# A change to a kernel

A Trainium2 kernel in raw Bass. Each change is traced through the code before it is run; then its result is given, and at the end why.

## The inputs

From the reference program:

~~~python
kernel_name = 'mk_cond_seq_d1_seqx_r2_1c16f7'
~~~

The reference program's inputs, by name, type and shape:

~~~text
x: float32 [16, 512, 512]
condB_gatescore: float32 [16]
L0_cond_Wq: float32 [512, 512]
L0_cond_bq: float32 [512]
L0_cond_Wk: float32 [512, 512]
L0_cond_bk: float32 [512]
L0_cond_Wv: float32 [512, 512]
L0_cond_bv: float32 [512]
L0_cond_Wo: float32 [512, 512]
L0_cond_bo: float32 [512]
L0_cond_W1: float32 [512, 2048]
L0_cond_b1: float32 [2048]
L0_cond_W2: float32 [2048, 512]
L0_cond_b2: float32 [512]
L0_cond_gamma1: float32 [512]
L0_cond_beta1: float32 [512]
L0_cond_gamma2: float32 [512]
L0_cond_beta2: float32 [512]
~~~

## The kernel

This version passes the check below. Parts that the changes do not touch are left out, as marked.

~~~python
from contextlib import ExitStack
import concourse.bass as bass
from concourse import mybir
ALU = mybir.AluOpType
ACT = mybir.ActivationFunctionType
AX_X = mybir.AxisListType.X
F32 = mybir.dt.float32
F16 = mybir.dt.float16
BF16 = mybir.dt.bfloat16
P = 128
T, C, NH, FF = 512, 512, 16, 2048
DH = C // NH
TT = T // P
DK = C // P
FJ = FF // P
# ... lines 16 to 18 left out
NORM_TO = 1024.0
TINY = 1e-12
# ... lines 21 to 66 stand in the diff
    out_rows = out.rearrange("b (t p) c -> b t p c", p=P)
    def column(v):
# ... lines 69 to 71 left out
    with ExitStack() as ctx:
        def sb(name, shape, dt=F32):
            return ctx.enter_context(nc.sbuf_tensor(name, shape, dt))
        def bank(name):
            return ctx.enter_context(nc.psum_tensor(name, [P, 512], F32))
        def sem(name):
            return ctx.enter_context(nc.semaphore(name))
# ... lines 79 to 87 left out
        w1_stage = w_stage.rearrange("p (k n) -> p k n", k=DK)
# ... lines 89 to 95 left out
        base = sb("base", [P, TT, C])
        probs = sb("probs", [P, 2, 512])
        pt_hi, pt_lo = sb("pt_hi", [P, 3, 512], F16), sb("pt_lo", [P, 3, 512], F16)
        ctx_rows = sb("ctx_rows", [P, C])
        ctx_hi, ctx_lo = sb("ctx_hi", [P, DK, P], F16), sb("ctx_lo", [P, DK, P], F16)
        att = sb("att", [P, C])
        xn = sb("xn", [P, 2, C])
        x1 = sb("x1", [P, C])
        out_sb = sb("out_sb", [P, C])
        bo_row, b2_row = sb("bo_row", [P, C]), sb("b2_row", [P, C])
        mask = sb("mask", [P, P], BF16)
        ident_b = sb("ident_b", [P, P], BF16)
        ident = sb("ident", [P, P])
        ones = out_sb[:, 0:P]
# ... lines 110 to 115 left out
        gate_now, gate_before = sb("gate_now", [P, 1]), sb("gate_before", [P, 1])
        gam1, bet1 = sb("gam1", [P, DK]), sb("bet1", [P, DK])
        gam2, bet2 = sb("gam2", [P, DK]), sb("bet2", [P, DK])
        b_qkv, b_1 = sb("b_qkv", [P, 3, DK]), sb("b_1", [P, FJ])
# ... lines 120 to 122 left out
        stat, pw, scale = sb("stat", [P, 6]), sb("pw", [P, 6]), sb("scale", [P, 6])
        c_half, c_eps = sb("c_half", [P, 6]), sb("c_eps", [P, 1])
        pad = sb("pad", [P, 1])
        gs = sb("gs", [P, 4, DK])
        exp_scale, exp_wide, log_p = sb("exp_scale", [P, 1]), sb("exp_wide", [P, TT]), sb("log_p", [P, TT])
        co, cf, inv_s1, prod = sb("co", [P, 1]), sb("cf", [P, 1]), sb("inv_s1", [P, 1]), sb("prod", [P, 3])
        score_ps = [bank("score0"), bank("score1")]
# ... lines 130 to 135 stand in the diff
        consts_made = sem("consts_made")
        squared = sem("squared")
        biased = sem("biased")
        stat_part = sem("stat_part")
        summed = sem("summed")
        stat_ready, powered = sem("stat_ready"), sem("powered")
        scaled = sem("scaled")
        chain = sem("chain")
        high_split, low_split = sem("high_split"), sem("low_split")
        bv_ready, bo_filled = sem("bv_ready"), sem("bo_filled")
        x_in = [sem("x_in0"), sem("x_in1")]
        res_in = [sem("res_in0"), sem("res_in1")]
# ... lines 148 to 154 stand in the diff
        exp_done, valued = sem("exp_done"), sem("valued")
        ctx_aux, ctx_ready = sem("ctx_aux"), sem("ctx_ready")
        wo_filled, att_ready = sem("wo_filled"), sem("att_ready")
        x1_ready, attb_ready, base_ready = sem("x1_ready"), sem("attb_ready"), sem("base_ready")
# ... lines 159 to 164 stand in the diff
        SPLITS = 3 * DK + 1
        @block.sync
        def _(sp):
            def stack_parts(i):
                for m, kinds in enumerate(((0, 0, 1), (0, 1, 0))):
                    sp.wait_ge(qkv_low, QKV * i + DK * (m + 1))
                    for part, kind in enumerate(kinds):
                        for j in range(HPT):
# ... lines 173 to 180 stand in the diff
                sp.dma_start(out_rows[f, t], out_sb[:]).then_inc(stored, 16)
            def iteration(i, nxt):
# ... lines 183 to 185 left out
                for t in range(TT):
                    store_out(i - 1, t)
                    sp.dma_start(base[:, t], x_rows[i, t]).then_inc(res_in[t % 2], 16)
                    if t < 2:
                        load_x(i, nxt, t + 2)
            for m, w in enumerate((wq, wk, wv, wo)):
# ... lines 192 to 198 stand in the diff
            load_x(0, 1, 2)
            sp.wait_ge(low_split, SPLITS + DK)
            sp.dma_start(w2_stage, w2.rearrange("(j p) c -> p j c", p=P)).then_inc(w2_in, 16)
            load_x(0, 1, 3)
            with sp.Fori(1, B - 1) as i:
                iteration(i, i + 1)
# ... lines 205 to 211 stand in the diff
            pool.memset(c_eps[:], EPS).then_inc(consts_made, 1)
            pool.memset(ones, 1.0).then_inc(consts_made, 1)
            pool.memset(ident[:], 0.0).then_inc(consts_made, 1)
# ... lines 215 to 223 left out
            def inverse_std(n, which):
                pool.wait_ge(row_stats, n)
                pool.tensor_tensor(veps[:, which:which + 1], mv[:, which, 1:2], c_eps[:],
                                   ALU.add).then_inc(row_veps, 1)
                pool.wait_ge(row_veps, n)
                pool.tensor_tensor(rstd[:, which:which + 1], veps[:, which:which + 1], c_half[:, 0:1],
                                   ALU.pow).then_inc(row_rstd, 1)
            def residual(i, t, first):
                pool.wait_ge(att_ready, TT * i + t + 1)
                if not first:
                    pool.wait_ge(res_in[t % 2], 16 * (TT // 2 * (i - 1) + t // 2 + 1))
                pool.tensor_tensor(x1[:], base[:, t], att[:], ALU.add).then_inc(x1_ready, 1)
                pool.wait_ge(x1_ready, TT * i + t + 1)
                pool.tensor_tensor(att[:], att[:], b2_row[:], ALU.add).then_inc(attb_ready, 1)
            def negate(i, g):
                heads = GROUPS[g][2]
                pool.wait_ge(maxed, NG * i + g + 1)
                pool.tensor_tensor(umax[:, g % 2, 0:heads], log_p[:, 0:heads], rmax[:, g % 2, 0:heads],
                                   ALU.subtract).then_inc(shifted, 1)
# ... lines 243 to 248 stand in the diff
                    pool.wait_ge(scaled, 1)
                negate(i, 0)
                for s in range(STEPS):
                    if s + 1 < NG:
                        negate(i, s + 1)
                    if first and s in (SETUP_1 + 2, SETUP_2 + 5):
                        k = 4 if s == SETUP_1 + 2 else 5
                        pool.wait_ge(stat_ready, k - 2)
                        pool.tensor_tensor(pw[:, k:k + 1], stat[:, k:k + 1], c_half[:, 0:1],
                                           ALU.pow).then_inc(powered, 1)
                    if s in W_EVAC:
                        residual(i, W_EVAC[s], first)
# ... lines 261 to 289 stand in the diff
                    act.wait_ge(qkv_filled, QKV * i + j + 1)
                    if m < 2:
                        act.activation(qk_parts[:, m, 0, n], dense_ps[j % 2][:], ACT.Identity,
# ... lines 293 to 313 stand in the diff
                    e = act.activation(probs[:, g % 2, a * width:(a + 1) * width],
                                       score_ps[g % 2][:, a * width:(a + 1) * width], ACT.Exp,
                                       bias=nmax[:, g % 2, a:a + 1], scale=exp_scale[:],
                                       accum_out=sums[:, qt % 2, h0 + a:h0 + a + 1])
                e.then_inc(exp_done, 1)
            def attention(i, first):
                for s in range(STEPS):
# ... lines 321 to 328 stand in the diff
                            act.wait_ge(w1_in, 16)
                            for k in range(DK):
                                act.activation(w1_hi[:, k], w1_stage[:, k], ACT.Square, scale=gam2[:, k:k + 1],
# ... lines 332 to 351 left out
            for m, v in enumerate((bq, bk, bv)):
                act.dma_start(b_qkv[:, m], column(v), allow_slow_non_contiguous=True).then_inc(cols_in, 16)
            act.dma_start(bo_row[:], row(bo)).then_inc(cols_in, 16)
# ... lines 355 to 362 stand in the diff
                for k in range(DK):
                    act.activation(w_hi[:, m, k], qkvo_stage[:, m, k], ACT.Square, scale=gam1[:, k:k + 1],
# ... lines 365 to 373 left out
            act.activation(w_hi[:, 3], qkvo_stage[:, 3], ACT.Copy, scale=scale[:, 3:4]).then_inc(high_split, 1)
            project(0, True)
            attention(0, True)
            with act.Fori(1, B) as i:
# ... lines 378 to 415 stand in the diff
                            if m < 2:
                                a, b = ws[:, m, k, n * P:(n + 1) * P], zs[:, k]
                            else:
                                a, b = zs[:, k, n * P:(n + 1) * P], ws[:, m, k]
# ... lines 420 to 438 stand in the diff
                            last = pe.matmul(ps[:], ws[:, k, j * P:(j + 1) * P], hs[:, k],
                                             start=(k == 0 and n == 0), stop=(k == DK - 1 and n == 2))
# ... lines 441 to 473 stand in the diff
                qt, h0, heads = GROUPS[g]
                width = (qt + 1) * P
                if g == 0:
                    pe.wait_ge(stacked, 16 * STACK_DMAS * (i + 1))
                if g >= 2 or not first:
                    pe.wait_ge(exp_done, NG * i + g - 1)
                for a in range(heads):
                    dt, j = divmod(h0 + a, HPT)
                    pe.matmul(score_ps[g % 2][:, a * width:(a + 1) * width],
                              stacks[0:PARTS * DH, 0, j, dt, qt * P:(qt + 1) * P],
                              stacks[0:PARTS * DH, 1, j, dt, 0:width], start=True, stop=False,
                              skip_group_check=True)
                    last = pe.matmul(score_ps[g % 2][:, a * width + qt * P:(a + 1) * width], ident_b[:], mask[:],
                                     start=False, stop=True, skip_group_check=True)
# ... lines 488 to 494 stand in the diff
                    cols = slice((h0 + a) * DH, (h0 + a + 1) * DH)
                    for kt in range(qt + 1):
                        b = slice((a * (qt + 1) + kt) * P, (a * (qt + 1) + kt + 1) * P)
                        for n, (ps, vs) in enumerate(((pt_hi, v_hi), (pt_hi, v_lo), (pt_lo, v_hi))):
                            last = pe.matmul(value_ps[qt % 2][:, cols], ps[:, g % 3, b], vs[:, kt, cols],
                                             start=(g == FIRST[qt] and a == 0 and kt == 0 and n == 0),
                                             stop=(g == LAST[qt] and a == heads - 1 and kt == qt and n == 2),
                                             skip_group_check=True)
                if g == LAST[qt]:
                    last.then_inc(valued, 1)
# ... lines 505 to 548 stand in the diff
                for n in range(DK):
                    for k in range(DK):
                        last = pe.matmul(dense_ps[0][:, m * DK + n:m * DK + n + 1],
# ... lines 552 to 558 left out
            for k in range(DK):
                last = pe.matmul(dense_ps[0][:], bv_wide[:, k], qkvo_stage[:, 3, k], start=(k == 0),
# ... lines 561 to 563 left out
            project(0, True)
            attention(0, True)
            with pe.Fori(1, B) as i:
# ... lines 567 to 573 stand in the diff
                    feed_2(B - 1, t, n)
        @block.vector
        def _(dve):
            steps = [0]
            def link(ins):
# ... lines 579 to 597 stand in the diff
                dve.memset(pad[:], 0.0)
                dve.bn_aggr(mv[:, which], st6[:, which]).then_inc(row_stats, 1)
            def norm(n, which, dst, rows, ready):
                dve.wait_ge(row_rstd, n)
                dve.tensor_scalar(dst, rows, mv[:, which, 0:1], rstd[:, which:which + 1], ALU.subtract,
                                  ALU.mult).then_inc(ready, 1)
            def project(i, first):
                for j in range(QKV):
                    m, n = j // DK, j % DK
                    dve.wait_ge(qkv_high, QKV * i + j + 1)
                    if m < 2:
                        dve.scalar_tensor_tensor(qk_parts[:, m, 1, n], dense_ps[j % 2][:], bs_qk[:, m, n:n + 1],
                                                 qk_parts[:, m, 0, n], ALU.add, ALU.subtract).then_inc(qkv_low, 1)
# ... lines 611 to 620 stand in the diff
                    dve.tensor_scalar(g_hi[:, j], probs[:, j % 2], scale[:, 4:5], None,
                                      ALU.mult).then_inc(g_high, 1)
                    dve.wait_ge(g_high, FJ * f + j + 1)
                    dve.scalar_tensor_tensor(g_lo[:, j], probs[:, j % 2], scale[:, 4:5], g_hi[:, j],
                                             ALU.mult, ALU.subtract).then_inc(g_low, 1)
            def maxima(i, g):
                qt, h0, heads = GROUPS[g]
                width = (qt + 1) * P
                ps = score_ps[g % 2][:, 0:heads * width].rearrange("p (a k) -> p a k", a=heads)
                dve.wait_ge(scored, NG * i + g + 1)
                dve.tensor_reduce(rmax[:, g % 2, 0:heads], ps, AX_X, ALU.max).then_inc(maxed, 1)
            def context(i, qt):
                dve.wait_ge(valued, TT * i + qt + 1)
                dve.wait_ge(exp_done, NG * i + LAST[qt] + 1)
                dve.reciprocal(rsums[:], sums[:, qt % 2]).then_inc(ctx_aux, 1)
                dve.wait_ge(ctx_aux, TT * i + qt + 1)
# ... lines 637 to 645 stand in the diff
                dve.scalar_tensor_tensor(base[:, t], att[:], gate_now[:], base[:, t], ALU.mult,
                                         ALU.add).then_inc(base_ready, 1)
# ... lines 648 to 661 stand in the diff
                    link(dve.tensor_reduce(red[:, 1, 0:1], sq_f[:, 0], AX_X, ALU.add))
                    dve.scalar_tensor_tensor(stat[:, 4:5], red[:, 0, 0:1], 1.0 / C, red[:, 1, 0:1], ALU.mult,
                                             ALU.add).then_inc(stat_part, 1)
                if s == SETUP_2 + 4:
                    dve.wait_ge(squared, SPLITS + 2 * DK)
                    dve.tensor_reduce(stat[:, 5:6], sq_f[:, 1], AX_X, ALU.add).then_inc(stat_part, 1)
# ... lines 668 to 674 stand in the diff
                    if k == 4:
# ... lines 676 to 681 stand in the diff
                        dve.tensor_scalar(gates_f[:], gates[:], cf[:], None, ALU.mult).then_inc(scaled, 1)
# ... lines 683 to 687 left out
                if SETUP_2 + 6 <= s < SETUP_2 + 6 + DK:
                    k = s - SETUP_2 - 6
                    dve.wait_ge(high_split, SPLITS + DK + k + 1)
                    rows = slice(4 * k, 4 * k + 4)
                    dve.scalar_tensor_tensor(w2_lo[:, rows], w2_stage[:, rows], scale[:, 5:6], w2_hi[:, rows],
                                             ALU.mult, ALU.subtract).then_inc(low_split, 1)
# ... lines 694 to 714 stand in the diff
                        if kind == "h2":
                            dve.wait_ge(x1_ready, TT * i + t + 1)
                            row_statistics(n, 1, x1[:])
# ... lines 718 to 720 left out
                    if s - 2 in W_EVAC:
                        t = W_EVAC[s - 2]
                        norm(taken["h2", t], 1, x1[:], x1[:], h2_ready)
                        base_rows(i, t)
                    if s + 1 in Z_T:
                        t = Z_T[s + 1]
# ... lines 727 to 754 stand in the diff
            link(dve.tensor_tensor(b_qkv[:].rearrange("p m k -> p (m k)"), b_qkv[:].rearrange("p m k -> p (m k)"),
                                   dense_ps[0][:, 0:3 * DK], ALU.add))
# ... lines 757 to 789 left out
            dve.scalar_tensor_tensor(w_lo[:, 3], qkvo_stage[:, 3], scale[:, 3:4], w_hi[:, 3], ALU.mult,
                                     ALU.subtract).then_inc(low_split, 1)
            dve.tensor_copy(gate_now[:], gates[:, 0:1]).then_inc(gate_set, 1)
            dve.wait_ge(gate_set, 1)
            dve.wait_ge(scaled, 1)
# ... lines 795 to 812 stand in the diff
_W = "L0_cond_"
_INS = ["x", "condB_gatescore"] + [_W + n for n in ("Wq", "bq", "Wk", "bk", "Wv", "bv", "Wo", "bo", "W1", "b1", "W2",
                                                   "b2", "gamma1", "beta1", "gamma2", "beta2")]
def kernel(**inputs):
# ... lines 817 to 821 left out
    for name in _INS:
        a = np.ascontiguousarray(inputs[name])
        arrays["in_" + name] = a
        args.append(nc.dram_tensor("in_" + name, a.shape, mybir.dt.from_np(a.dtype), kind="ExternalInput").ap())
    shape = inputs["x"].shape
    args.append(nc.dram_tensor("out_0", shape, F32, kind="ExternalOutput").ap())
# ... lines 828 to 830 left out
~~~

## The check

Each version is built for the chip and then run in the instruction-level simulator with its race detector on. The run must end, and the outputs must be finite and agree with the reference within bounds. A version can fail by a data race, a semaphore race, a deadlock, NaN or inf, wrong values, a read of memory that it has not written, or a refusal by the build. The simulator fills memory that was never written with NaN and refuses most reads of bytes that still belong to an earlier tile.

## Change 1, to the kernel above

~~~diff
--- before.py
+++ after.py
@@ -21,46 +21,52 @@
 LOG_P = 6.931471805599453
 MASKED = -1e30
 COLS, CONSTS = 11, 9
-H2_AT = 5
 GROUPS = [(qt, h0, max(1, TT // (qt + 1) if qt < 2 else 1))
           for qt in range(TT) for h0 in range(0, NH, max(1, TT // (qt + 1) if qt < 2 else 1))]
 NG = len(GROUPS)
 FIRST = [min(g for g, x in enumerate(GROUPS) if x[0] == qt) for qt in range(TT)]
 LAST = [max(g for g, x in enumerate(GROUPS) if x[0] == qt) for qt in range(TT)]
-STEPS = NG + 5
+STEPS = NG + 3
+TAIL_CTX, TAIL_W, TAIL_ROWS, TAIL_H2 = 0, 2, 3, 6
 F_MMS, W_MMS = 3 * FJ, 3 * DK
-DENSE = [(kind, t, n) for t in range(TT) for kind, m in (("F", F_MMS), ("W", W_MMS)) for n in range(m)
-         if (kind, t) != ("W", TT - 1)]
-QUOTA = [5] * 28 + [4] * 17 + [6, 6, 6, 2]
-assert sum(QUOTA) == len(DENSE) and len(QUOTA) == STEPS
-CUT = [sum(QUOTA[:s]) for s in range(STEPS + 1)]
+QUOTA = [10, 8, 6] + [5] * (LAST[2] - 2) + [4] * (LAST[3] - LAST[2]) + [5, 5, 5]
+assert sum(QUOTA) == TT * F_MMS + (TT - 1) * W_MMS and len(QUOTA) == STEPS
+CTX_EVAC = {LAST[qt] + 4: qt for qt in range(TT)}
+W_AT = {LAST[qt] + 7: qt for qt in range(TT - 1)}
+FILLERS = []
+_f = [("F", t, n) for t in range(TT) for n in range(F_MMS)]
+_w = []
+for _s in range(STEPS):
+    if _s in W_AT:
+        _w += [("W", W_AT[_s], n) for n in range(W_MMS)]
+    _n = min(len(_w), QUOTA[_s])
+    FILLERS.append(_w[:_n] + _f[:QUOTA[_s] - _n])
+    _w, _f = _w[_n:], _f[QUOTA[_s] - _n:]
+assert not _w and not _f
 def step_of(kind, t):
-    at = max(n for n, x in enumerate(DENSE) if x[:2] == (kind, t))
-    return max(s for s in range(STEPS) if CUT[s] <= at)
-CTX_EVAC = {LAST[qt] + 4: qt for qt in range(TT)}
-Z_T = {5: 0, 13: 1, 24: 2, 36: 3}
+    return max(s for s in range(STEPS) if any(x[:2] == (kind, t) for x in FILLERS[s]))
+Z_T = {5: 0, 14: 1, 22: 2, 30: 3}
 F_EVAC = {step_of("F", t) + 1: t for t in range(TT)}
 W_EVAC = {step_of("W", t) + 1: t for t in range(TT - 1)}
-OTHERS = [[] for _ in range(STEPS)]
-for _s in range(STEPS):
-    if _s - 1 in CTX_EVAC:
-        OTHERS[_s].append(("ctx", CTX_EVAC[_s - 1]))
-    if _s in Z_T:
-        OTHERS[_s].append(("z", Z_T[_s]))
+W_DONE = [sum(e < s for e in W_EVAC) for s in range(STEPS)]
+_W_STEPS = [s for s in range(STEPS) if any(x[0] == "W" for x in FILLERS[s])]
+SIDE = [[] for _ in range(STEPS)]
+for _s, _t in list(CTX_EVAC.items())[:TT - 1]:
+    SIDE[_s + 1].append(("ctx", _t))
+for _s, _t in Z_T.items():
+    SIDE[_s].append(("z", _t))
 for _s, _t in W_EVAC.items():
-    OTHERS[next(s for s in range(_s + 4, STEPS) if not OTHERS[s])].append(("h2", _t))
-assert max(map(len, OTHERS)) == 1
+    SIDE[next(s for s in range(_s + 4, STEPS) if not SIDE[s] and s not in _W_STEPS)].append(("h2", _t))
+assert max(map(len, SIDE)) == 1 and not any(SIDE[s] for s in _W_STEPS)
+CTX_TURN = {t: s for s in range(STEPS) for kind, t in SIDE[s] if kind == "ctx"}
+W_START = {t: s for s, t in W_AT.items()}
 ROWS_AT = [[("h2", W_EVAC.get(s - 1))] * (s - 1 in W_EVAC) + [("z", Z_T.get(s + 2))] * (s + 2 in Z_T)
            for s in range(STEPS)]
 SETUP_1, SETUP_2 = 10, 28
-_ORDER = [job for s in range(STEPS) for job in [("p", s - 1)] * (1 <= s <= NG) + OTHERS[s]]
-PLACE = {("h2", TT - 1): 0} | {job: n + 1 for n, job in enumerate(_ORDER)}
-PER_T = 1 + len(_ORDER)
-assert PER_T % 2 == 0 and len(F_EVAC) == TT and max(F_EVAC) < STEPS + 1
-def ring(i, job):
-    return PER_T * i + (TT - 1) + PLACE[job]
-def slot(job):
-    return (TT - 1 + PLACE[job]) % 2
+_ORDER = [("ctx", TT - 1), ("h2", TT - 1)] + [job for jobs in SIDE for job in jobs]
+assert _ORDER[-1] == ("h2", TT - 2)
+def side(i, job):
+    return len(_ORDER) * i + (TT - 2) + _ORDER.index(job)
 def build(nc, x, gate, wq, bq, wk, bk, wv, bv, wo, bo, w1, b1, w2, b2, gamma1, beta1, gamma2, beta2, out):
     B = x.shape[0]
     x_rows = x.rearrange("b (t p) c -> b t p c", p=P)
@@ -130,6 +136,7 @@
         trans_ps = [bank("trans0"), bank("trans1")]
         value_ps = [bank("value0"), bank("value1")]
         dense_ps = [bank("dense0"), bank("dense1")]
+        side_ps, ff_ps = dense_ps
         cols_in, x_first = sem("cols_in"), sem("x_first")
         w_in = [sem(f"w_in{m}") for m in range(4)]
         w1_in, w2_in = sem("w1_in"), sem("w2_in")
@@ -148,7 +155,8 @@
         row_aux, row_stats = sem("row_aux"), sem("row_stats")
         row_veps, row_rstd = sem("row_veps"), sem("row_rstd")
         z_ready, h2_ready = sem("z_ready"), sem("h2_ready")
-        t_filled, t_high, t_low = sem("t_filled"), sem("t_high"), sem("t_low")
+        side_filled, side_high, side_low = sem("side_filled"), sem("side_high"), sem("side_low")
+        p_filled, p_high, p_low = sem("p_filled"), sem("p_high"), sem("p_low")
         qkv_filled, qkv_high, qkv_low = sem("qkv_filled"), sem("qkv_high"), sem("qkv_low")
         stacked = sem("stacked")
         scored, maxed, shifted, neg_ready = sem("scored"), sem("maxed"), sem("shifted"), sem("neg_ready")
@@ -159,6 +167,8 @@
         gate_set = sem("gate_set")
         f1_filled, gelu_done, g_high, g_low = sem("f1_filled"), sem("gelu_done"), sem("g_high"), sem("g_low")
         f2_filled, out_ready, stored = sem("f2_filled"), sem("out_ready"), sem("stored")
+        def hidden_bank(j):
+            return trans_ps[1] if j == FJ - 1 else dense_ps[j % 2]
         block = ctx.enter_context(nc.Block())
         STACK_DMAS = 2 * PARTS * HPT
         QKV = 3 * DK
@@ -173,8 +183,8 @@
                             sp.dma_start(stacks[DH * part:DH * (part + 1), m, j],
                                          qk_parts[DH * j:DH * (j + 1), m, kind]).then_inc(stacked, 16)
             def load_x(i, nxt, t):
-                before = ring(i, ("z", t - 2)) if t >= 2 else ring(i - 1, ("z", t + 2))
-                sp.wait_ge(t_filled, before + 1)
+                before = side(i, ("z", t - 2)) if t >= 2 else side(i - 1, ("z", t + 2))
+                sp.wait_ge(side_filled, before + 1)
                 sp.dma_start(xn[:, t % 2], x_rows[nxt, t]).then_inc(x_in[t % 2], 16)
             def store_out(f, t):
                 sp.wait_ge(out_ready, TT * f + t + 2)
@@ -192,7 +202,7 @@
                 sp.dma_start(qkvo_stage[:, m], w.rearrange("(k p) c -> p k c", p=P)).then_inc(w_in[m], 16)
             stack_parts(0)
             for t in range(2):
-                sp.wait_ge(t_filled, t + 3)
+                sp.wait_ge(side_filled, t + 3)
                 sp.dma_start(xn[:, t], x_rows[1, t]).then_inc(x_in[t], 16)
             sp.wait_ge(stacked, 16 * STACK_DMAS)
             sp.dma_start(w1_stage, w1.rearrange("(k p) n -> p k n", p=P)).then_inc(w1_in, 16)
@@ -205,7 +215,7 @@
             iteration(B - 1, B - 1)
             for t in range(TT):
                 store_out(B - 1, t)
-            sp.wait_ge(stored, 16 * TT * B)
+            sp.wait_ge(stored, 16 * (TT * B + 1))
         @block.gpsimd
         def _(pool):
             pool.memset(c_half[:], -0.5).then_inc(consts_made, 1)
@@ -243,6 +253,9 @@
                 pool.wait_ge(shifted, NG * i + g + 1)
                 pool.tensor_tensor(nmax[:, g % 2, 0:heads], umax[:, g % 2, 0:heads], exp_wide[:, 0:heads],
                                    ALU.mult).then_inc(neg_ready, 1)
+            def tail(i):
+                residual(i - 1, TT - 1, False)
+                inverse_std(TT + 2 * TT * i, 1)
             def attention(i, first):
                 n = TT + 2 * TT * i
                 if first:
@@ -261,29 +274,29 @@
                     for kind, t in ROWS_AT[s]:
                         n = n + 1
                         inverse_std(n, int(kind == "h2"))
-                residual(i, TT - 1, first)
-                inverse_std(n + 1, 1)
             for t in range(TT):
                 inverse_std(t + 1, 0)
             pool.wait_ge(stat_ready, 1)
             pool.tensor_tensor(pw[:, 0:4], stat[:, 0:4], c_half[:, 0:4], ALU.pow).then_inc(powered, 1)
             attention(0, True)
+            residual(0, TT - 1, True)
+            inverse_std(3 * TT, 1)
             with pool.Fori(1, B) as i:
                 attention(i, False)
+                tail(i + 1)
         @block.scalar
         def _(act):
             def high(i, job):
-                kind, n = job
-                act.wait_ge(t_filled, ring(i, job) + 1)
-                high_of(kind, n, slot(job))
-            def high_of(kind, n, b):
-                if kind == "p":
-                    width = GROUPS[n][2] * (GROUPS[n][0] + 1) * P
-                    act.activation(pt_hi[:, n % 3, 0:width], trans_ps[b][:, 0:width], ACT.Copy).then_inc(t_high, 1)
-                    return
+                act.wait_ge(side_filled, side(i, job) + 1)
+                high_of(*job, trans_ps[0] if job[1] == TT - 1 and job[0] != "z" else side_ps)
+            def probs_high(i, g):
+                width = GROUPS[g][2] * (GROUPS[g][0] + 1) * P
+                act.wait_ge(p_filled, NG * i + g + 1)
+                act.activation(pt_hi[:, g % 3, 0:width], trans_ps[g % 2][:, 0:width], ACT.Copy).then_inc(p_high, 1)
+            def high_of(kind, n, ps):
                 dst = {"ctx": ctx_hi, "z": z_hi, "h2": h2_hi}[kind]
                 dst = dst[:] if kind == "ctx" else dst[:, :, n * P:(n + 1) * P]
-                act.activation(dst, trans_ps[b][:].rearrange("p (k t) -> p k t", k=DK), ACT.Copy).then_inc(t_high, 1)
+                act.activation(dst, ps[:].rearrange("p (k t) -> p k t", k=DK), ACT.Copy).then_inc(side_high, 1)
             def project(i, first):
                 for j in range(QKV):
                     m, n = j // DK, j % DK
@@ -293,21 +306,23 @@
                                        bias=bs_qk[:, m, n:n + 1]).then_inc(qkv_high, 1)
                     else:
                         act.activation(v_hi[:, n], dense_ps[j % 2][:], ACT.Copy).then_inc(qkv_high, 1)
-                    if j == H2_AT and not first:
+                    if j == TAIL_CTX and not first:
+                        high(i, ("ctx", TT - 1))
+                    if j == TAIL_H2 and not first:
                         high(i, ("h2", TT - 1))
             def feed_1(f):
                 for j in range(FJ):
                     act.wait_ge(f1_filled, FJ * f + j + 1)
                     if j >= 2:
                         act.wait_ge(g_low, FJ * f + j - 1)
-                    act.activation(probs[:, j % 2], dense_ps[j % 2][:], ACT.Gelu, bias=b_1[:, j:j + 1],
+                    act.activation(probs[:, j % 2], hidden_bank(j)[:], ACT.Gelu, bias=b_1[:, j:j + 1],
                                    scale=inv_s1[:]).then_inc(gelu_done, 1)
             def exps(i, g, first):
                 qt, h0, heads = GROUPS[g]
                 width = (qt + 1) * P
                 act.wait_ge(neg_ready, NG * i + g + 1)
                 if g < 2 and not first:
-                    act.wait_ge(g_low, FJ * i)
+                    act.wait_ge(g_low, FJ * i - 1 + g)
                 if g == FIRST[qt] and (qt >= 2 or not first):
                     act.wait_ge(ctx_ready, TT * i + qt - 1)
                 for a in range(heads):
@@ -321,8 +336,8 @@
                     if s < NG:
                         exps(i, s, first)
                     if 1 <= s <= NG:
-                        high(i, ("p", s - 1))
-                    for job in OTHERS[s]:
+                        probs_high(i, s - 1)
+                    for job in SIDE[s]:
                         high(i, job)
                     if first:
                         if s == SETUP_1:
@@ -355,8 +370,8 @@
             act.dma_start(b2_row[:], row(b2)).then_inc(cols_in, 16)
             act.dma_start(gates[:], row(gate)).then_inc(cols_in, 16)
             for t in range(TT):
-                act.wait_ge(t_filled, t + 1)
-                high_of("z", t, t % 2)
+                act.wait_ge(side_filled, t + 1)
+                high_of("z", t, trans_ps[t % 2])
             act.wait_ge(cols_in, 16 * COLS)
             for m in range(3):
                 act.wait_ge(w_in[m], 16)
@@ -378,38 +393,52 @@
                 project(i, False)
                 feed_1(i - 1)
                 attention(i, False)
+            high(B, ("ctx", TT - 1))
             high(B, ("h2", TT - 1))
             feed_1(B - 1)
         @block.tensor
         def _(pe):
-            def turn(i, job):
+            def turn(ps, src, filled):
+                for b, block_in in enumerate(src):
+                    last = pe.transpose(ps[:, b * P:(b + 1) * P], block_in, ident[:])
+                last.then_inc(filled, 1)
+            def probs_turn(i, g, first):
+                pe.wait_ge(exp_done, NG * i + g + 1)
+                if g >= 2 or not first:
+                    pe.wait_ge(p_low, NG * i + g - 1)
+                if g == 1 and not first:
+                    pe.wait_ge(gelu_done, FJ * i)
+                turn(trans_ps[g % 2], [probs[:, g % 2, b * P:(b + 1) * P]
+                                       for b in range(GROUPS[g][2] * (GROUPS[g][0] + 1))], p_filled)
+            def side_turn(i, job, ps):
                 kind, n = job
-                pe.wait_ge(t_low, ring(i, job) - 1)
-                if kind == "p":
-                    pe.wait_ge(exp_done, NG * i + n + 1)
-                    src = [probs[:, n % 2, b * P:(b + 1) * P] for b in range(GROUPS[n][2] * (GROUPS[n][0] + 1))]
-                elif kind == "ctx":
-                    pe.wait_ge(ctx_ready, TT * i + n + 1)
-                    src = [ctx_rows[:, k * P:(k + 1) * P] for k in range(DK)]
+                if kind == "ctx":
+                    pe.wait_ge(ctx_ready, TT * (i - (n == TT - 1)) + n + 1)
+                    rows = ctx_rows[:]
                 elif kind == "z":
                     pe.wait_ge(z_ready, TT * (i + 1) + n + 1)
-                    src = [xn[:, n % 2, k * P:(k + 1) * P] for k in range(DK)]
+                    rows = xn[:, n % 2]
                 else:
                     pe.wait_ge(h2_ready, TT * (i - (n == TT - 1)) + n + 1)
-                    src = [x1[:, k * P:(k + 1) * P] for k in range(DK)]
-                for b, block_in in enumerate(src):
-                    last = pe.transpose(trans_ps[slot(job)][:, b * P:(b + 1) * P], block_in, ident[:])
-                last.then_inc(t_filled, 1)
+                    rows = x1[:]
+                turn(ps, [rows[:, k * P:(k + 1) * P] for k in range(DK)], side_filled)
+            def tail_step(i, j):
+                if j == TAIL_CTX:
+                    pe.wait_ge(p_low, NG * i)
+                    side_turn(i, ("ctx", TT - 1), trans_ps[0])
+                if j == TAIL_W:
+                    for n in range(W_MMS):
+                        output(i - 1, TT - 1, n, trans_ps[1])
+                if j == TAIL_H2:
+                    side_turn(i, ("h2", TT - 1), trans_ps[0])
             def project(i, first):
-                pe.wait_ge(t_low, TT if first else ring(i - 1, ("z", TT - 1)) + 1)
+                pe.wait_ge(side_low, TT if first else side(i - 1, ("h2", TT - 2)) + 1)
                 for j in range(QKV):
                     m, n = j // DK, j % DK
                     ps = dense_ps[j % 2]
                     if j >= 2:
                         pe.wait_ge(qkv_low, QKV * i + j - 1)
                     elif j == 1 and not first:
-                        pe.wait_ge(att_ready, TT * i)
-                    elif not first:
                         pe.wait_ge(out_ready, TT * i - TT + 1)
                     for k in range(DK):
                         for ws, zs in ((w_hi, z_hi), (w_hi, z_lo), (w_lo, z_hi)):
@@ -420,19 +449,21 @@
                             last = pe.matmul(ps[:], a, b, start=(k == 0 and ws is w_hi and zs is z_hi),
                                              stop=(k == DK - 1 and ws is w_lo))
                     last.then_inc(qkv_filled, 1)
-                    if j == H2_AT and not first:
-                        turn(i, ("h2", TT - 1))
+                    if not first:
+                        tail_step(i, j)
             def feed_1(f, last_item=False):
-                pe.wait_ge(t_low, ring(f + 1, ("h2", TT - 1)) + 1)
+                pe.wait_ge(side_low, side(f + 1, ("h2", TT - 1)) + 1)
                 for j in range(FJ):
-                    ps = dense_ps[j % 2]
+                    ps = hidden_bank(j)
+                    if j == FJ - 2 and not last_item:
+                        scores(f + 1, 0, False)
                     if j >= 2:
                         pe.wait_ge(gelu_done, FJ * f + j - 1)
                     elif not last_item:
                         pe.wait_ge(qkv_low, QKV * (f + 2) - 1 + j)
-                    elif j == 0:
+                    elif j == 1:
                         pe.wait_ge(out_ready, TT * f + 1)
-                    else:
+                    if j == FJ - 1:
                         pe.wait_ge(att_ready, TT * (f + 1))
                     for k in range(DK):
                         for n, (ws, hs) in enumerate(((w1_hi, h2_hi), (w1_hi, h2_lo), (w1_lo, h2_hi))):
@@ -441,33 +472,30 @@
                     last.then_inc(f1_filled, 1)
             def feed_2(f, t, n):
                 if n == 0 and t == 0:
+                    pe.wait_ge(g_low, FJ * (f + 1) - 2)
+                elif n == F_MMS - 6 and t == 0:
                     pe.wait_ge(g_low, FJ * (f + 1))
                 elif n == 0:
                     pe.wait_ge(out_ready, TT * f + t + 1)
                 j = n // 3
                 gsrc, wsrc = ((g_hi, w2_hi), (g_hi, w2_lo), (g_lo, w2_hi))[n % 3]
-                mm = pe.matmul(dense_ps[0][:], gsrc[:, j, t * P:(t + 1) * P], wsrc[:, j],
+                mm = pe.matmul(ff_ps[:], gsrc[:, j, t * P:(t + 1) * P], wsrc[:, j],
                                start=(n == 0), stop=(n == F_MMS - 1))
                 if n == F_MMS - 1:
                     mm.then_inc(f2_filled, 1)
-            def output(i, t, n, first):
+            def output(i, t, n, ps):
                 if n == 0:
-                    pe.wait_ge(t_low, ring(i, ("ctx", t)) + 1)
-                    if t > 0:
-                        pe.wait_ge(att_ready, TT * i + t)
-                    elif first:
-                        pe.wait_ge(qkv_low, QKV)
-                    else:
-                        pe.wait_ge(gelu_done, FJ * i)
+                    pe.wait_ge(side_low, side(i + (t == TT - 1), ("ctx", t)) + 1 + (
+                        sum(map(len, SIDE[CTX_TURN[t] + 1:W_START[t]])) if t < TT - 1 else 0))
                 k = n // 3
                 csrc, wsrc = ((ctx_hi, w_hi), (ctx_hi, w_lo), (ctx_lo, w_hi))[n % 3]
-                mm = pe.matmul(dense_ps[1][:], csrc[:, k], wsrc[:, 3, k], start=(n == 0), stop=(n == W_MMS - 1))
+                mm = pe.matmul(ps[:], csrc[:, k], wsrc[:, 3, k], start=(n == 0), stop=(n == W_MMS - 1))
                 if n == W_MMS - 1:
                     mm.then_inc(wo_filled, 1)
             def dense(i, first, jobs):
                 for kind, t, n in jobs:
                     if kind == "W":
-                        output(i, t, n, first)
+                        output(i, t, n, side_ps)
                     elif not first:
                         feed_2(i - 1, t, n)
             def scores(i, g, first):
@@ -488,7 +516,7 @@
                 last.then_inc(scored, 1)
             def values(i, g, first):
                 qt, h0, heads = GROUPS[g]
-                pe.wait_ge(t_low, ring(i, ("p", g)) + 1)
+                pe.wait_ge(p_low, NG * i + g + 1)
                 if g == FIRST[qt] and (qt >= 2 or not first):
                     pe.wait_ge(ctx_ready, TT * i + qt - 1)
                 for a in range(heads):
@@ -505,44 +533,47 @@
             def ff_setup(s):
                 if s == SETUP_1:
                     pe.wait_ge(w1_in, 16)
+                    pe.wait_ge(qkv_low, QKV)
                     for j in range(FJ):
                         for k in range(DK):
-                            last = pe.matmul(dense_ps[0][:, j:j + 1], w1_stage[:, k, j * P:(j + 1) * P],
+                            last = pe.matmul(ff_ps[:, j:j + 1], w1_stage[:, k, j * P:(j + 1) * P],
                                              bet2[:, k:k + 1], start=(k == 0), stop=(k == DK - 1))
                     last.then_inc(biased, 1)
                 if s in (SETUP_1 + 2, SETUP_2 + 5):
                     k = 4 if s == SETUP_1 + 2 else 5
                     pe.wait_ge(stat_part, k - 2)
-                    pe.matmul(dense_ps[0][:, k:k + 1], ones, stat[:, k:k + 1], start=True,
+                    pe.matmul(ff_ps[:, k:k + 1], ones, stat[:, k:k + 1], start=True,
                               stop=True).then_inc(summed, 1)
             def attention(i, first):
-                scores(i, 0, first)
+                if first:
+                    scores(i, 0, first)
                 for s in range(STEPS):
-                    jobs = DENSE[CUT[s]:CUT[s + 1]]
+                    jobs = FILLERS[s]
                     half = (len(jobs) + 1) // 2
                     if s + 1 < NG:
                         scores(i, s + 1, first)
                     if 1 <= s <= NG:
-                        turn(i, ("p", s - 1))
+                        probs_turn(i, s - 1, first)
                     dense(i, first, jobs[:half])
-                    for job in OTHERS[s]:
-                        turn(i, job)
+                    for job in SIDE[s]:
+                        if job == ("z", 0):
+                            pe.wait_ge(qkv_low if first else gelu_done, QKV if first else FJ * i)
+                        else:
+                            pe.wait_ge(side_low, side(i, job))
+                        if W_DONE[s]:
+                            pe.wait_ge(att_ready, TT * i + W_DONE[s])
+                        side_turn(i, job, side_ps)
                     dense(i, first, jobs[half:])
                     if 3 <= s < NG + 3:
                         values(i, s - 3, first)
                     if first:
                         ff_setup(s)
-                for n in range(W_MMS):
-                    output(i, TT - 1, n, first)
             pe.wait_ge(consts_made, CONSTS)
             for t in range(TT):
                 pe.wait_ge(z_ready, t + 1)
                 if t >= 2:
-                    pe.wait_ge(t_low, t - 1)
-                for k in range(DK):
-                    last = pe.transpose(trans_ps[t % 2][:, k * P:(k + 1) * P], xn[:, t % 2, k * P:(k + 1) * P],
-                                        ident[:])
-                last.then_inc(t_filled, 1)
+                    pe.wait_ge(side_low, t - 1)
+                turn(trans_ps[t % 2], [xn[:, t % 2, k * P:(k + 1) * P] for k in range(DK)], side_filled)
             pe.wait_ge(cols_in, 16 * COLS)
             for m in range(3):
                 pe.wait_ge(w_in[m], 16)
@@ -567,7 +598,8 @@
                 project(i, False)
                 feed_1(i - 1)
                 attention(i, False)
-            turn(B, ("h2", TT - 1))
+            for j in range(QKV):
+                tail_step(B, j)
             feed_1(B - 1, last_item=True)
             for t in range(TT):
                 for n in range(F_MMS):
@@ -579,19 +611,32 @@
                 steps[0] += 1
                 ins.then_inc(chain, 1)
                 dve.wait_ge(chain, steps[0])
-            def low_of(kind, n, b):
-                if kind == "p":
-                    width = GROUPS[n][2] * (GROUPS[n][0] + 1) * P
-                    dve.tensor_tensor(pt_lo[:, n % 3, 0:width], trans_ps[b][:, 0:width],
-                                      pt_hi[:, n % 3, 0:width], ALU.subtract).then_inc(t_low, 1)
-                    return
+            def low_of(kind, n, ps):
                 hi, lo = {"ctx": (ctx_hi, ctx_lo), "z": (z_hi, z_lo), "h2": (h2_hi, h2_lo)}[kind]
                 cols = slice(0, P) if kind == "ctx" else slice(n * P, (n + 1) * P)
-                dve.tensor_tensor(lo[:, :, cols], trans_ps[b][:].rearrange("p (k t) -> p k t", k=DK),
-                                  hi[:, :, cols], ALU.subtract).then_inc(t_low, 1)
+                dve.tensor_tensor(lo[:, :, cols], ps[:].rearrange("p (k t) -> p k t", k=DK),
+                                  hi[:, :, cols], ALU.subtract).then_inc(side_low, 1)
             def low(i, job):
-                dve.wait_ge(t_high, ring(i, job) + 1)
-                low_of(*job, slot(job))
+                dve.wait_ge(side_high, side(i, job) + 1)
+                low_of(*job, trans_ps[0] if job[1] == TT - 1 and job[0] != "z" else side_ps)
+            def probs_low(i, g):
+                width = GROUPS[g][2] * (GROUPS[g][0] + 1) * P
+                dve.wait_ge(p_high, NG * i + g + 1)
+                dve.tensor_tensor(pt_lo[:, g % 3, 0:width], trans_ps[g % 2][:, 0:width],
+                                  pt_hi[:, g % 3, 0:width], ALU.subtract).then_inc(p_low, 1)
+            def tail_step(i, j):
+                if j == TAIL_CTX:
+                    low(i, ("ctx", TT - 1))
+                if j == TAIL_W:
+                    attention_rows(i - 1, TT - 1, trans_ps[1])
+                if j == TAIL_ROWS:
+                    dve.wait_ge(x1_ready, TT * i)
+                    row_statistics(TT + 2 * TT * i, 1, x1[:])
+                if j == TAIL_ROWS + 1:
+                    base_rows(i - 1, TT - 1)
+                    norm(TT + 2 * TT * i, 1, x1[:], x1[:], h2_ready)
+                if j == TAIL_H2:
+                    low(i, ("h2", TT - 1))
             def row_statistics(n, which, rows):
                 dve.bn_stats(st6[:, which], rows).then_inc(row_aux, 1)
                 dve.wait_ge(row_aux, n)
@@ -611,10 +656,12 @@
                     else:
                         dve.tensor_tensor(v_lo[:, n], dense_ps[j % 2][:], v_hi[:, n],
                                           ALU.subtract).then_inc(qkv_low, 1)
-                    if j == H2_AT and not first:
-                        low(i, ("h2", TT - 1))
+                    if not first:
+                        tail_step(i, j)
             def feed_1(f, last_item=False):
                 for j in range(FJ):
+                    if j == FJ - 2 and not last_item:
+                        maxima(f + 1, 0)
                     dve.wait_ge(gelu_done, FJ * f + j + 1)
                     if j == 0 and not last_item:
                         dve.wait_ge(stacked, 16 * STACK_DMAS * (f + 2))
@@ -637,9 +684,9 @@
                 dve.tensor_tensor(ctx_rows[:].rearrange("p (h d) -> p h d", h=NH),
                                   value_ps[qt % 2][:].rearrange("p (h d) -> p h d", h=NH),
                                   rsums[:].unsqueeze(2).to_broadcast([P, NH, DH]), ALU.mult).then_inc(ctx_ready, 1)
-            def attention_rows(i, t):
+            def attention_rows(i, t, ps):
                 dve.wait_ge(wo_filled, TT * i + t + 1)
-                dve.scalar_tensor_tensor(att[:], dense_ps[1][:], co[:], bo_row[:], ALU.mult,
+                dve.scalar_tensor_tensor(att[:], ps[:], co[:], bo_row[:], ALU.mult,
                                          ALU.add).then_inc(att_ready, 1)
             def base_rows(i, t):
                 dve.wait_ge(attb_ready, TT * i + t + 1)
@@ -648,14 +695,13 @@
             def output_rows(f, t):
                 dve.wait_ge(f2_filled, TT * f + t + 1)
                 dve.wait_ge(base_ready, TT * (f + 1))
-                if t:
-                    dve.wait_ge(stored, 16 * (TT * f + t))
-                dve.scalar_tensor_tensor(out_sb[:], dense_ps[0][:], gate_before[:], base[:, t], ALU.mult,
+                dve.wait_ge(stored, 16 * (TT * f + t + 1))
+                dve.scalar_tensor_tensor(out_sb[:], ff_ps[:], gate_before[:], base[:, t], ALU.mult,
                                          ALU.add).then_inc(out_ready, 1)
             def ff_setup(s):
                 if s == SETUP_1 + 1:
                     dve.wait_ge(biased, 2)
-                    link(dve.tensor_tensor(b_1[:], b_1[:], dense_ps[0][:, 0:FJ], ALU.add))
+                    link(dve.tensor_tensor(b_1[:], b_1[:], ff_ps[:, 0:FJ], ALU.add))
                     link(dve.tensor_tensor(sq_b[:], b_1[:], b_1[:], ALU.mult))
                     link(dve.tensor_reduce(red[:, 0, 0:1], sq_b[:], AX_X, ALU.add))
                     dve.wait_ge(squared, SPLITS + DK)
@@ -668,7 +714,7 @@
                 if s in (SETUP_1 + 2, SETUP_2 + 5):
                     k = 4 if s == SETUP_1 + 2 else 5
                     dve.wait_ge(summed, k - 2)
-                    dve.tensor_scalar(stat[:, k:k + 1], dense_ps[0][:, k:k + 1], TINY, None,
+                    dve.tensor_scalar(stat[:, k:k + 1], ff_ps[:, k:k + 1], TINY, None,
                                       ALU.add).then_inc(stat_ready, 1)
                     dve.wait_ge(powered, k - 2)
                     link(dve.tensor_scalar(scale[:, k:k + 1], pw[:, k:k + 1], NORM_TO, None, ALU.mult))
@@ -676,6 +722,7 @@
                         link(dve.reciprocal(inv_s1[:], scale[:, 4:5]))
                         dve.tensor_scalar(gs[:, 3], gam2[:], scale[:, 4:5], None, ALU.mult).then_inc(scaled, 1)
                     else:
+                        dve.memset(pad[:], 0.0).then_inc(stored, 16)
                         link(dve.tensor_tensor(prod[:, 2:3], scale[:, 4:5], scale[:, 5:6], ALU.mult))
                         dve.reciprocal(cf[:], prod[:, 2:3]).then_inc(out_ready, 1)
                         dve.wait_ge(out_ready, 1)
@@ -694,21 +741,22 @@
             def attention(i, first):
                 n = TT + 2 * TT * i
                 taken = {}
-                maxima(i, 0)
+                if first:
+                    maxima(i, 0)
                 for s in range(STEPS):
-                    lows = [("p", s - 2)] * (2 <= s <= NG + 1) + OTHERS[s - 1] * (s > 0)
-                    if s + 1 < NG and len(lows) == 1:
+                    if s in F_EVAC and not first:
+                        output_rows(i - 1, F_EVAC[s])
+                    if s + 1 < NG:
                         maxima(i, s + 1)
-                    for job in lows:
-                        low(i, job)
-                    if s + 1 < NG and len(lows) != 1:
-                        maxima(i, s + 1)
+                    if 2 <= s <= NG + 1:
+                        probs_low(i, s - 2)
+                    if s > 0:
+                        for job in SIDE[s - 1]:
+                            low(i, job)
                     if s in CTX_EVAC:
                         context(i, CTX_EVAC[s])
-                    if s in F_EVAC and not first:
-                        output_rows(i - 1, F_EVAC[s])
                     if s in W_EVAC:
-                        attention_rows(i, W_EVAC[s])
+                        attention_rows(i, W_EVAC[s], side_ps)
                     for kind, t in ROWS_AT[s]:
                         n = n + 1
                         taken[kind, t] = n
@@ -727,28 +775,20 @@
                         norm(taken["z", t], 0, xn[:, t % 2], xn[:, t % 2], z_ready)
                     if first:
                         ff_setup(s)
-                for job in OTHERS[STEPS - 1]:
-                    low(i, job)
-                if STEPS in F_EVAC and not first:
-                    output_rows(i - 1, F_EVAC[STEPS])
-                attention_rows(i, TT - 1)
-                dve.wait_ge(x1_ready, TT * (i + 1))
-                row_statistics(n + 1, 1, x1[:])
-                base_rows(i, TT - 1)
-                norm(n + 1, 1, x1[:], x1[:], h2_ready)
+                context(i, TT - 1)
                 if not first:
-                    dve.wait_ge(stored, 16 * TT * i)
+                    output_rows(i - 1, TT - 1)
             for t in range(TT):
                 dve.wait_ge(x_first, 32)
                 row_statistics(t + 1, 0, base[:, t])
                 if t >= 2:
-                    dve.wait_ge(t_filled, t - 1)
+                    dve.wait_ge(side_filled, t - 1)
                 norm(t + 1, 0, xn[:, t % 2], base[:, t], z_ready)
                 if t >= 1:
-                    dve.wait_ge(t_high, t)
-                    low_of("z", t - 1, (t - 1) % 2)
-            dve.wait_ge(t_high, TT)
-            low_of("z", TT - 1, (TT - 1) % 2)
+                    dve.wait_ge(side_high, t)
+                    low_of("z", t - 1, trans_ps[(t - 1) % 2])
+            dve.wait_ge(side_high, TT)
+            low_of("z", TT - 1, trans_ps[(TT - 1) % 2])
             dve.wait_ge(consts_made, CONSTS)
             dve.wait_ge(cols_in, 16 * COLS)
             dve.wait_ge(biased, 1)
@@ -795,18 +835,19 @@
             project(0, True)
             attention(0, True)
             with dve.Fori(1, B) as i:
+                project(i, False)
                 dve.wait_ge(base_ready, TT * i)
                 dve.tensor_copy(gate_now[:], gates[:, bass.ds(i, 1)]).then_inc(gate_set, 1)
                 dve.wait_ge(out_ready, TT * (i - 1) + 1)
                 dve.tensor_copy(gate_before[:], gates_f[:, bass.ds(i - 1, 1)]).then_inc(gate_set, 1)
+                feed_1(i - 1)
                 dve.wait_ge(gate_set, 2 * i + 1)
-                project(i, False)
-                feed_1(i - 1)
                 attention(i, False)
             dve.wait_ge(out_ready, TT * (B - 1) + 1)
             dve.tensor_copy(gate_before[:], gates_f[:, B - 1:B]).then_inc(gate_set, 1)
             dve.wait_ge(gate_set, 2 * B)
-            low(B, ("h2", TT - 1))
+            for j in range(QKV):
+                tail_step(B, j)
             feed_1(B - 1, last_item=True)
             for t in range(TT):
                 output_rows(B - 1, t)
~~~

### Trace

1. The hunks, in order.
- Schedule constants: STEPS, QUOTA, FILLERS, W_AT, F_EVAC, W_EVAC, Z_T, SIDE and `side(i, job)` replace DENSE, CUT and the ring.
- Banks: `side_ps, ff_ps = dense_ps`. `hidden_bank(15)` is `trans_ps[1]`.
- Semaphores: `t_*` splits into `side_*` and `p_*`.
- SP: waits use `side_filled`. The last `stored` wait grows by 16.
- Pool: the last residual moves into `tail`.
- ACT: `probs_high` is separate, and the tail highs sit in `project`. The `g_low` wait becomes `FJ * i - 1 + g`.
- PE: `probs_turn`, `side_turn` and `tail_step` are new. `scores(f + 1, 0)` moves into `feed_1`. Waits on `feed_2` and `output` change.
- DVE: `probs_low` and `tail_step` are new. `output_rows` moves to the front of a step, and a `memset(pad)` increments `stored`. The gate copies move.

2. Groups. qt 0 has 4 groups (0..3), qt 1 has 8 (4..11), qt 2 has 16 (12..27) and qt 3 has 16 (28..43). NG = 44, LAST = [3, 11, 27, 43], STEPS = 47. QUOTA is 10, 8, 6, then 25 fives (steps 3..27), 16 fours (28..43) and 3 fives. The sum is 24+125+64+15 = 228 = 192+36, so the assertion holds.

3. Fillers. W_AT = {10:0, 18:1, 34:2}. W takes 5, 5, 2 at steps 10..12, 5, 5, 2 at 18..20 and 4, 4, 4 at 34..36. Running F totals are 24 after step 2, 49 after 7, 59 after 9, 62 after 12, 87 after 17, 90 after 20, 95 after 21, 100 after 22, 125 after 27, 145 after 32 and 192 after 46. F tiles end at 48, 96, 144 and 192, so F_EVAC = {8:0, 23:1, 33:2, 47:3}. W_EVAC = {13:0, 21:1, 37:2}. SIDE holds z0@5, ctx0@8, z1@14, ctx1@16, h2 0@17, z2@22, h2 1@25, z3@30, ctx2@32, h2 2@41. Both SIDE assertions hold.

4. Numbering. `len(_ORDER)` is 12. The set-up z turns are 0..3, item 0's side jobs are 4..13, and `side(1, ("ctx", 3))` = 14. The counts agree on PE, ACT and DVE.

5. Does the side bank collide with W? `output(i, 1, 0)` waits for ctx1's low plus one (h2 0@17), and z2 waits `att_ready` at 2. `W_DONE[22]` = 2 because 21 < 22. That closes it.

6. Is `trans_ps[1]` free for hidden tile 15? `pe.wait_ge(att_ready, TT * (f + 1))` orders the tail W read before it, and `gelu_done, FJ * i` guards `probs_turn` for g = 1. `exps` for g = 0 reuses `probs[:, 0]` after `g_low` reaches 16i-1, which covers j = 14. All closed.

7. Does the double source of `stored` race? The DVE memset increments it before the first `out_ready` increment. The first store waits for `out_ready` 2, produced by `output_rows`, which waits for `stored` 16. Ordered.

8. The tail for i = 1. PE at j = 0 turns ctx3 after `p_low` 44, at j = 2 it runs W into `trans_ps[1]`, and DVE increments `att_ready` to 4. Pool adds base and att, with row number TT+2TT = 12 on both engines. PE turns h2 3 at j = 6. The gate copy follows `project`, so `base_rows(0, 3)` sees the old gate. No cycle here.

9. Does `output_rows` at the front of a step keep PE moving? At step 22 the first half of the F jobs holds F(1, 47), then F(2, 0), which waits for `out_ready` from DVE step 23. Everything therefore rests on DVE finishing step 22.

10. What does DVE need at step 22 of item 1? `ROWS_AT[22]` holds ("h2", 1), since 21 is in W_EVAC, so `dve.wait_ge(x1_ready, TT * i + t + 1)` asks for 6. The sixth increment is Pool's `residual(1, 1)`. It is issued at Pool step 21 and first runs `pool.wait_ge(res_in[t % 2], 16 * (TT // 2 * (i - 1) + t // 2 + 1))`, which is `res_in[1]` ≥ 16.

11. Who raises `res_in[1]` to 16? SP does so in iteration(1): `store_out(i - 1, t)`, then `sp.dma_start(base[:, t], x_rows[i, t])`. For t = 1, `store_out(0, 1)` waits for `out_ready` ≥ TT*0+1+2 = 3. The three increments are set-up, `output_rows(0, 0)` and `output_rows(0, 1)`. The third is issued at `F_EVAC[23]`, in DVE step 23.

12. The cycle: DVE step 22 waits for `x1_ready` 6, Pool waits for `res_in[1]` 16, SP waits for `out_ready` 3, and that increment stands behind DVE step 22 on the same queue. The base load cannot come earlier, because `output_rows(0, 1)` still reads `base[:, 1]`. Lines 183 to 185 are left out, but the store and load pair for every t is printed, and it is SP's only printed increment of `res_in`.

13. Could an off-by-one dissolve this? F tile 1 covers indices 48..95. After step 21 there are 95 jobs issued, indices 0..94, so index 95 falls in step 22 and F_EVAC is 23. Moving that evacuation to step 22 would have been enough, because `output_rows` stands first there. W tile 1 ends at step 20. For t = 0 the order is 8 before 13 and for t = 2 it is 33 before 37, so only t = 1 is inverted. The old DENSE list put every F(t) before W(t), so the inversion comes with the change.

14. Does item 0 escape? With `first` true Pool skips the `res_in` wait and no `output_rows` runs, so item 0 finishes. SP's `with sp.Fori(1, B - 1)` and closing `iteration(B - 1, B - 1)` show that item 1 runs.

15. Weighing. The banks, side counts, `stored` and tail order close. The four-queue cycle at item 1, step 22 holds on every schedule, since each link is a semaphore wait or program order on one queue. No race or wrong value was found ahead of it. The forecast is a hang in the first non-first attention.

Verdict before the run: it deadlocks (chance of passing: 4 in 100).

### Result

The version deadlocked.

~~~text
DeadlockException: Deadlock detected!
simulate(): machine quiescent with 13 timeline(s) still parked — deadlock:
  Core 0: DVE waits for PL, PL waits for SP, SP waits for DVE.
  The program has branches, so an instruction said to be still to come may never run.
  Core 0: DVE is stuck at I-6286 (BNStats, kernel.py:641): x1_ready (Sem151) is 5 and must be >= 6. PL I-670 (TensorTensor, kernel.py:245) adds 1 on each pass of its loop, and PL is stuck in that loop at I-737; 3 more instructions would add to it.
  Core 0: PL is stuck at I-737 (TensorTensor, kernel.py:245): res_in1 (Sem124) is 0 and must be >= 16. SP I-188 (DMACopy, kernel.py:198) would add 16, but comes 3 instructions after I-6618, where SP is stuck; 3 more instructions would add to it.
  Core 0: SP is stuck at I-6618 (FusedRegOps, just before kernel.py
~~~

## Trying a fix

Steps 10 to 13 already found this cycle: `x1_ready` 5 of 6 on DVE is `ROWS_AT[22]`, `res_in1` 0 of 16 on Pool is `residual(1, 1)`, and SP's cut line fits `out_ready` 3. One filler earlier puts F index 95 in step 21.

~~~diff
--- before.py
+++ after.py
@@ -30,5 +30,5 @@
 TAIL_CTX, TAIL_W, TAIL_ROWS, TAIL_H2 = 0, 2, 3, 6
 F_MMS, W_MMS = 3 * FJ, 3 * DK
-QUOTA = [10, 8, 6] + [5] * (LAST[2] - 2) + [4] * (LAST[3] - LAST[2]) + [5, 5, 5]
+QUOTA = [10, 8, 7] + [5] * (LAST[2] - 2) + [4] * (LAST[3] - LAST[2]) + [5, 5, 4]
 assert sum(QUOTA) == TT * F_MMS + (TT - 1) * W_MMS and len(QUOTA) == STEPS
 CTX_EVAC = {LAST[qt] + 4: qt for qt in range(TT)}
~~~

The sum stays 228 and the F total reaches 96 after step 21, so F_EVAC becomes {8:0, 22:1, 33:2, 47:3} while W_EVAC and SIDE keep their steps. `output_rows` now precedes the `x1_ready` wait in DVE step 22, and `F(2, 0)` waits only for that. Tiles 0 and 2 were already in order. The remaining risk is a fault in the later steps or the tails, which the hang hid. Chance of passing: 80 in 100.

The patched version passed the check.

The run confirms that the patch cures the deadlock and that nothing behind it fails the check; it was not run on a chip. Tile 1's evacuation comes in DVE step 22, ahead of the `x1_ready` wait. One place in the quota moves from step 46 to step 2; the separate banks and the early scores stay. Nothing asserts the order: on the `QUOTA` line, a later edit can break it again, and no assertion would show it.

## Why change 1 failed

The deciding rule comes from the code: a queue cannot pass a wait whose increment depends on its own later instruction. In the earlier passing kernel, `DENSE` put every F(t) before W(t), so the output that frees `base[:, t]` came first. A chip would hang too: the Trainium skill's page "Debugging Trainium Hangs" names unsatisfiable semaphore waits as a cause (not run).

The trace in hindsight. The forecast was right, with the true cause. Steps 10 to 12 decided it. Step 15 is false in "four-queue cycle": the cycle has three queues, DVE, Pool and SP; PE only waits beside it. Step 10 is false in "first runs" for the `res_in` wait: `pool.wait_ge(att_ready, TT * i + t + 1)` comes first, and is met. Step 12 rested partly on left-out lines of `iteration`; the message settles that SP's load stands behind its own wait. Step 13's remark that step 22 would be enough is borne out by the patched version. The closings of steps 5 to 8 were open after the first result, which stopped in item 1; the patched version passes the check with those lines unchanged.

To carry over. When a static schedule is re-laid so that two job streams advance independently, tabulate the evacuation steps per tile and check that the evacuation which frees a reloaded buffer comes before any wait on the same queue that depends, through other engines, on that reload.
